# A change to a kernel

A Trainium2 kernel in raw Bass. Each change is traced through the code before it is run; then its result is given, and at the end why.

## The inputs

From the reference program:

~~~python
kernel_name = 'mk_xattn_seq_d1_seqx_r4_e9e1e8'
~~~

The reference program's inputs, by name, type and shape:

~~~text
x: float32 [4, 1024, 256]
ctx_1024: float32 [4, 77, 256]
L0_xattn_Wq: float32 [256, 256]
L0_xattn_Wkv: float32 [512, 256]
L0_xattn_Wo: float32 [256, 256]
L0_xattn_bo: float32 [256]
L0_xattn_ln_q_g: float32 [256]
L0_xattn_ln_q_b: float32 [256]
L0_xattn_ln_kv_g: float32 [256]
L0_xattn_ln_kv_b: float32 [256]
L0_xattn_W1: float32 [1024, 256]
L0_xattn_b1: float32 [1024]
L0_xattn_W2: float32 [256, 1024]
L0_xattn_b2: float32 [256]
~~~

## The kernel

This version passes the check below. Parts that the changes do not touch are left out, as marked.

~~~python
from contextlib import ExitStack
import concourse.bass as bass
from concourse import mybir
F32 = mybir.dt.float32
F32R = mybir.dt.float32r
ALU = mybir.AluOpType
ACT = mybir.ActivationFunctionType
AX = mybir.AxisListType
P = 128
B, NQ, NK, D = 4, 1024, 77, 256
H = 16
HD = D // H
DFF = 4 * D
C = 512
QT = C // P
KT = D // P
FT = DFF // P
NC = B * NQ // C
CPB = NQ // C
HPT = P // HD
NP = H // 2
QPT = P // 32
# ... lines 23 to 25 left out
EPS = 1e-5
GQ, BQ, GKV, BKV, B1 = 0, KT, 2 * KT, 3 * KT, 4 * KT
NPAR = 4 * KT + FT
# ... lines 29 to 32 left out
def first(c):
    return isinstance(c[0], int) and c == (0, 0)
def upto(c, n, k=0):
    i, u = c
    return i * (2 * n) + (n * u + k)
def build(nc, x, ctx_in, wqT, wkvT, woT, w1T, w2T, params, bo_d, b2_d, out):
    x_d = x.rearrange("b (h q p) d -> (b h) p q d", q=QT, p=P)
    out_d = out.rearrange("b (h q p) d -> (b h) p q d", q=QT, p=P)
    es = ExitStack()
    with es:
        def sb(name, shape, dt=F32):
            return es.enter_context(nc.sbuf_tensor(name, shape, dt))
        def sem(name):
            return es.enter_context(nc.semaphore(name))
        wq = [sb(f"wq_{s}", [P, KT, D], F32R) for s in ("hi", "lo")]
        wo = [sb(f"wo_{s}", [P, KT, D], F32R) for s in ("hi", "lo")]
        w1 = [sb(f"w1_{s}", [P, KT, DFF], F32R) for s in ("hi", "lo")]
        w2 = [sb(f"w2_{s}", [P, FT, D], F32R) for s in ("hi", "lo")]
        par = sb("par", [P, NPAR])
        q_bias = sb("q_bias", [P, KT])
        bo_row = sb("bo_row", [P, D])
        b2_row = sb("b2_row", [P, D])
        ident = sb("ident", [P, P])
        head_mask = sb("head_mask", [P, HPT])
        pick = sb("pick", [H, H, NK])
        neg_half = sb("neg_half", [P, QT])
        eps = sb("eps", [P, QT])
        k_split = [sb(f"k_{s}", [P, KT, B * NK], F32R) for s in ("hi", "lo")]
        k_diag = [sb(f"k_diag_{s}", [P, KT, HPT, NK], F32R) for s in ("hi", "lo")]
        k_stack = sb("k_stack", [KROWS, H, NK], F32R)
        v_all = sb("v_all", [NK, B, D])
        v_ones = sb("v_ones", [NK, H, 2, HD])
        xs = [sb(f"x_{u}", [P, QT, D]) for u in range(2)]
        stats = sb("stats", [P, QT, 6])
# ... lines 67 to 72 stand in the diff
        q_stack = sb("q_stack", [KROWS, NP, C], F32R)
        neg_max = sb("neg_max", [P, QT, H])
        neg_max_t = sb("neg_max_t", [H, C], F32R)
        probs = sb("probs", [P, PTR, 2, C])
        o_raw = sb("o_raw", [P, QT, C])
        rsum = sb("rsum", [P, QT, H])
        o_nat = xn
        x2 = [sb(f"x2_{u}", [P, QT, D]) for u in range(2)]
        x2t = [sb(f"x2t_{s}", [P, KT, C], F32R) for s in ("hi", "lo")]
        h_full = sb("h_full", [P, FT, C])
        h = [sb(f"h_{s}", [P, FT, C], F32R) for s in ("hi", "lo")]
        q_stack_v = q_stack[:, :, :].rearrange("p (t g) n -> p t g n", t=KT)
        k_stack_v = k_stack[:, :, :].rearrange("p (t g e) k -> p t g (e k)", t=KT, e=2)
        k_diag_v = [kd[:, :, :, :].rearrange("p t (g e) k -> p t g (e k)", e=2) for kd in k_diag]
        w1_raw = h_full[:, 0:4, :].rearrange("p f n -> p (f n)").rearrange("p (k n) -> p k n", k=KT)
        w2_raw = h_full[:, 4:8, :].rearrange("p f n -> p (f n)").rearrange("p (f n) -> p f n", f=FT)
        pv_flat = probs[:, :, :, :].rearrange("p a b n -> p (a b n)")
        wkv_raw = pv_flat[:, 0:1024].rearrange("p (k n) -> p k n", k=KT)
        wq_raw = pv_flat[:, 1024:1536].rearrange("p (k n) -> p k n", k=KT)
        wo_raw = pv_flat[:, 1536:2048].rearrange("p (k n) -> p k n", k=KT)
        or_flat = o_raw[:, :, :].rearrange("p a n -> p (a n)")
        ctx = or_flat[0:NK, 0:B * D].rearrange("p (b n) -> p b n", b=B)
        ctx_t = or_flat[:, B * D:B * D + KT * B * NK].rearrange("p (k n) -> p k n", k=KT)
        ps = es.enter_context(nc.psum_tensor("ps", [P, 8, 512], F32))
# ... lines 97 to 102 stand in the diff
            ident_zeroed ident_ready mask_set mask_low mask_ready pick_zeroed pick_ready pick_loaded half_set
# ... lines 104 to 110 stand in the diff
            ot_ps rsum_ready o_nat_ready at_ps o_hi_ready o_lo_ready op_ps x2_ready
            x2t_ps x2_hi_ready x2_lo_ready x2b_ready h_ps h_full_ready h_hi_ready h_lo_ready
            y_ps y_ready""".split()
        S = {n: sem(n) for n in names}
        x_loaded = [sem(f"x_loaded_{u}") for u in range(2)]
        out_stored = [sem(f"out_stored_{u}") for u in range(2)]
        block = es.enter_context(nc.Block())
        FIRST = (0, 0)
        Q_DMAS, K_DMAS = 3 * QPT + 1, 3 * QPT
# ... lines 120 to 125 stand in the diff
                down = step(c, -2) if p is None or p >= 2 else None
                nxt = step(c, 1) if p is None or p + 1 < NC else None
# ... lines 128 to 134 stand in the diff
                for u in range(2):
                    phase((i, u))
# ... lines 137 to 139 left out
        def _(sp):
# ... lines 141 to 149 stand in the diff
                if down is not None:
                    i, u = down
                    sp.wait_ge(S["y_ready"], upto(down, 2, 2))
                    sp.dma_start(out_d[i * 2 + u], x2[u][:]).then_inc(out_stored[u], 16)
            def part2(tail, front, up, new_batch):
                if front is None:
                    return
# ... lines 157 to 163 stand in the diff
                                         f32(k_diag_v[s][32 * g:32 * g + 32, :, g, :])
                                         ).then_inc(S["k_stack_loaded"], 16)
                for r, s, ready in ((0, 0, "q_hi_ready"), (2, 0, "q_hi_ready"), (1, 1, "q_lo_ready")):
                    sp.wait_ge(S[ready], upto(front, KT, KT))
                    for g in range(QPT):
                        sp.dma_start(f32(q_stack_v[32 * r:32 * r + 32, :, g, :]), f32(qt[s][32 * g:32 * g + 32, :, :])
                                     ).then_inc(S["q_stack_loaded"], 16)
                sp.wait_ge(S["mt_ready"], upto(front, 1, 1))
                sp.dma_start(f32(q_stack[96:KROWS, :, :]),
                             f32(neg_max_t[:]).unsqueeze(1).broadcast_to([H, NP, C])
                             ).then_inc(S["q_stack_loaded"], 16)
                i, u = step(front, 1)
# ... lines 176 to 181 stand in the diff
        @block.gpsimd
        def _(pool):
            pool.memset(ident[:], 0.0).then_inc(S["ident_zeroed"], 1)
            pool.memset(head_mask[:], 1.0).then_inc(S["mask_set"], 1)
            pool.memset(pick[:], 0.0).then_inc(S["pick_zeroed"], 1)
            pool.memset(neg_half[:], -0.5).then_inc(S["half_set"], 1)
            pool.memset(eps[:], EPS).then_inc(S["half_set"], 1)
            pool.memset(v_ones[:], 1.0).then_inc(S["v_set"], 1)
# ... lines 190 to 193 left out
            pool.affine_select(out=head_mask[:], in_=head_mask[:], compare_op=ALU.is_ge, fill=0.0, base=0,
                               pattern=[[-HD, HPT]], channel_multiplier=1).then_inc(S["mask_low"], 1)
            pool.wait_ge(S["mask_low"], 1)
            pool.affine_select(out=head_mask[:], in_=head_mask[:], compare_op=ALU.is_ge, fill=0.0,
                               base=HD - 1, pattern=[[HD, HPT]], channel_multiplier=-1
                               ).then_inc(S["mask_ready"], 1)
            pool.wait_ge(S["pick_zeroed"], 1)
            pool.affine_select(out=pick[:], in_=pick[:], compare_op=ALU.not_equal, fill=1.0, base=0,
# ... lines 202 to 216 stand in the diff
                                   ALU.add).then_inc(S["xbo_ready"], 1)
# ... lines 218 to 232 stand in the diff
                    pool.wait_ge(S["x2t_ps"], upto(tail, KT, KT))
                    pool.tensor_tensor(x2[u][:], x2[u][:], b2_row[:].unsqueeze(1).broadcast_to([P, QT, D]),
                                       ALU.add).then_inc(S["x2b_ready"], 1)
# ... lines 236 to 253 stand in the diff
                if first(core):
                    act.wait_ge(S["wq_lo_ready"], KT)
                    act.wait_ge(S["wo_lo_ready"], 1)
                for g in range(NP):
                    act.wait_ge(S["st_ps"], upto(core, NP, g + 1))
                    if g >= PTR:
# ... lines 260 to 265 stand in the diff
                        return
                    for f in fs:
                        if f == 0:
                            if first(up):
                                act.wait_ge(S["w1_lo_ready"], 1)
                                act.wait_ge(S["w2_lo_ready"], 1)
                            else:
                                act.wait_ge(S["h_lo_ready"], upto(step(up, -1), FT // 2, FT // 2))
# ... lines 274 to 303 stand in the diff
                        act.wait_ge(S["at_ps"], upto(tail, KT, k + 1))
                        act.activation(xt[0][:, k, :], BANK[AB[k]], ACT.Copy).then_inc(S["o_hi_ready"], 1)
                silu(3, 4, 5, 6, 7)
                if tail is not None:
                    for k in range(KT):
                        act.wait_ge(S["x2t_ps"], upto(tail, KT, k + 1))
                        act.activation(x2t[0][:, k, :], BANK[AB[k]], ACT.Copy).then_inc(S["x2_hi_ready"], 1)
            phases(act, part1, part2)
        @block.vector
        def _(dve):
            dve.wait_ge(S["ctx_loaded"], 16)
            for b in range(B):
# ... lines 316 to 326 stand in the diff
                for q in range(QT):
                    dve.bn_stats(stats[:, q, :], xs[u][:, q, :]).then_inc(S["stats_ready"], 1)
                dve.wait_ge(S["stats_ready"], upto(c, QT, QT))
            def mean_var(c):
                for q in range(QT):
                    dve.bn_aggr(mv[:, q, :], stats[:, q, :]).then_inc(S["mv_ready"], 1)
            def normalise(c):
                _, u = c
                dve.wait_ge(S["rstd_ready"], upto(c, 1, 1))
# ... lines 336 to 356 stand in the diff
                                  ).then_inc(S["wq_hi_ready"], 1)
            for k in range(KT):
                dve.wait_ge(S["wq_hi_ready"], k + 1)
# ... lines 360 to 369 stand in the diff
                t = slice(2 * g, 2 * g + 2)
# ... lines 371 to 373 left out
                dve.tensor_tensor(h[1][:, t, :], h_full[:, t, :], f32(h[0][:, t, :]), ALU.subtract
                                  ).then_inc(S["h_lo_ready"], 1)
            def save_o(c, *js):
                if c is not None:
                    for j in js:
                        dve.wait_ge(S["pv_ps"], upto(c, QT, j + 1))
                        dve.tensor_copy(o_raw[:, j, :], BANK[AB[j % 2]]).then_inc(S["o_raw_ready"], 1)
            def part1(core, down, nxt):
                if nxt is not None:
                    stats_of(nxt)
                if down is not None:
# ... lines 385 to 394 stand in the diff
                    for s in range(2):
                        dve.wait_ge(S["y_ps"], upto(down, 2, s + 1))
                        y = x2[u][:, 2 * s:2 * s + 2, :]
# ... lines 398 to 424 stand in the diff
                        o_v = BANK[AB[q % 2]].rearrange("p (h e d) -> p h e d", h=H, e=2)
                        dve.reciprocal(rsum[:, q, :], o_v[:, :, 1, 0]).then_inc(S["rsum_ready"], 1)
                        dve.wait_ge(S["rsum_ready"], upto(tail, QT, q + 1))
                        dve.tensor_tensor(o_nat[:, q, :].rearrange("p (h d) -> p h d", h=H), o_v[:, :, 0, :],
                                          rsum[:, q, :].unsqueeze(2).broadcast_to([P, H, HD]), ALU.mult
                                          ).then_inc(S["o_nat_ready"], 1)
# ... lines 431 to 448 stand in the diff
                    i, u = tail
                    if not (isinstance(i, int) and i == 0):
                        dve.wait_ge(out_stored[u], i * 16)
                    dve.wait_ge(S["xbo_ready"], upto(tail, 1, 1))
                    for s in range(2):
                        dve.wait_ge(S["op_ps"], upto(tail, 2, s + 1))
                        q = slice(2 * s, 2 * s + 2)
# ... lines 456 to 466 stand in the diff
                    for k in range(KT):
                        dve.wait_ge(S["x2_hi_ready"], upto(tail, KT, k + 1))
                        dve.tensor_tensor(x2t[1][:, k, :], BANK[AB[k]], f32(x2t[0][:, k, :]), ALU.subtract
                                          ).then_inc(S["x2_lo_ready"], 1)
            phases(dve, part1, part2)
        @block.tensor
        def _(pe):
            def turn(dst, src, n=P):
                return pe.transpose(dst, src, ident[0:n, 0:n])
            pe.wait_ge(S["ident_ready"], 1)
            for k in range(KT):
                for b in range(B):
# ... lines 479 to 505 stand in the diff
                if j == 0 and not first(core):
                    pe.wait_ge(S["x2_lo_ready"], upto(step(core, -1), KT, KT))
                if j >= 2:
                    pe.wait_ge(S["o_raw_ready"], upto(core, QT, j - 1))
                pe.wait_ge(S["exp_ready"], upto(core, NP, 2 * j + 2))
                for n in range(4):
                    last = pe.matmul(BANK[AB[j % 2]][32 * n:32 * n + 32, :],
                                     v_ones[:, 4 * j + n, :, :].rearrange("k e d -> k (e d)"),
                                     probs[0:NK, (2 * j + n // 2) % PTR, n % 2, :], start=True, stop=True,
                                     tile_position=(0, 32 * n))
                last.then_inc(S["pv_ps"], 1)
            def part1(core, down, nxt):
                def down_tile(f):
# ... lines 519 to 526 left out
                    for s in range(2):
                        for q in range(2):
                            for n, (a, w) in enumerate(SPLITS):
                                last = pe.matmul(BANK[CD[s]][:, q * D:(q + 1) * D],
# ... lines 531 to 533 left out
                        if f == FT - 1:
                            last.then_inc(S["y_ps"], 1)
                down_tile(0)
                down_tile(1)
                for g in range(NP):
                    if core is not None:
                        if g == 0:
                            pe.wait_ge(S["q_stack_loaded"], upto(core, Q_DMAS * 16, Q_DMAS * 16))
                            if first(core):
                                pe.wait_ge(S["pick_loaded"], 16)
                            if core[1] == 0:
                                pe.wait_ge(S["k_stack_loaded"], core[0] * (K_DMAS * 16) + K_DMAS * 16)
                        if g >= 2:
                            pe.wait_ge(S["exp_ready"], upto(core, NP, g - 1))
                        for e in range(2):
# ... lines 549 to 554 stand in the diff
                        values(core, (g - 3) // 2)
            def part2(tail, front, up, new_batch):
                def up_tiles(*fs):
                    if up is None:
                        return
                    for f in fs:
                        if f == 0:
                            pe.wait_ge(S["x2_lo_ready"], upto(up, KT, KT))
# ... lines 563 to 569 stand in the diff
                        for n, (w, a) in enumerate(SPLITS):
                            for k in range(KT):
                                last = pe.matmul(BANK[CD[f % 2]], w1[w][:, k, f * P:(f + 1) * P], x2t[a][:, k, :],
                                                 start=(n == 0 and k == 0), stop=(n == 2 and k == KT - 1))
                        last.then_inc(S["h_ps"], 1)
                def turn_o(*qs):
                    if tail is None:
                        return
                    for q in qs:
# ... lines 579 to 581 left out
                            pe.wait_ge(S["o_nat_ready"], upto(tail, QT, q - 1))
# ... lines 583 to 630 stand in the diff
                    for k in range(KT):
                        for q in range(QT):
# ... lines 633 to 639 stand in the diff
                    pe.wait_ge(S["o_lo_ready"], upto(tail, KT, KT))
                    for s in range(2):
                        for q in range(2):
                            m = 0
                            for a, w in SPLITS:
                                for k in range(KT):
                                    last = pe.matmul(BANK[AB[s]][:, q * D:(q + 1) * D],
                                                     xt[a][:, k, (2 * s + q) * P:(2 * s + q + 1) * P], wo[w][:, k, :],
                                                     start=(m == 0), stop=(m == 3 * KT - 1))
# ... lines 649 to 665 stand in the diff
                    for k in range(KT):
                        for q in range(QT):
                            last = turn(BANK[AB[k]][:, q * P:(q + 1) * P], x2[u][:, q, k * P:(k + 1) * P])
                        last.then_inc(S["x2t_ps"], 1)
            phases(pe, part1, part2)
def kernel(**inputs):
# ... lines 672 to 679 left out
    arrays = {
        "x": a["x"], "ctx": a["ctx_1024"],
# ... lines 682 to 694 left out
~~~

## The check

Each version is built for the chip and then run in the instruction-level simulator with its race detector on. The run must end, and the outputs must be finite and agree with the reference within bounds. A version can fail by a data race, a semaphore race, a deadlock, NaN or inf, wrong values, a read of memory that it has not written, or a refusal by the build. The simulator fills memory that was never written with NaN and refuses most reads of bytes that still belong to an earlier tile. The race detector takes semaphore waits and drains, with what follows from them, as order. Queue order serves between TensorE's matmuls and transposes, except in the row-tile case below; on another engine it does not order a compute instruction's write after an earlier compute instruction's read, whatever the distance. It also counts as data races, when nothing orders them, two engines on one PSUM bank and 32-partition quadrant, reads included; two matmuls from different row tiles of one tiling mode into one bank and quadrant; and two Pool instructions in which different Q7 cores both read or both write the same 16 partitions, the cores being counted from each operand's start partition. A wait on an engine's compute instruction covers its earlier compute instructions. Most reads of SBUF or PSUM bytes last written under another tensor's name are refused, padding included.

## Change 1, to the kernel above

~~~diff
--- before.py
+++ after.py
@@ -67,6 +67,8 @@
         mv = sb("mv", [P, QT, 2])
         var_eps = sb("var_eps", [P, QT])
         rstd = sb("rstd", [P, QT])
+        ctx_mv = sb("ctx_mv", [NK, B, 2])
+        ctx_rstd = sb("ctx_rstd", [NK, B])
         xn = sb("xn", [P, QT, D])
         xt = [sb(f"xt_{s}", [P, KT, C], F32R) for s in ("hi", "lo")]
         qt = [sb(f"qt_{s}", [P, KT, C], F32R) for s in ("hi", "lo")]
@@ -97,6 +99,7 @@
         PAIR = [ps[:, 0:2, :], ps[:, 2:4, :]]
         BANK = {"A": ps[:, 4, :], "B": ps[:, 5, :], "C": ps[:, 6, :], "D": ps[:, 7, :]}
         AB, CD = "AB", "CD"
+        CD_BANKS = [BANK["C"], BANK["D"]]
         TURNED = [PAIR[0][:, 0, :], PAIR[1][:, 0, :]]
         PROJ = [PAIR[0][:, 1, :], PAIR[1][:, 1, :]]
         names = """ctx_loaded wkv_loaded wq_loaded wo_loaded w1_loaded w2_loaded par_loaded rows_loaded
@@ -104,7 +107,7 @@
             v_set ctx_stats ctx_mv ctx_var ctx_rstd ctx_normed ctx_ps ctx_t_ready
             kd_ps kd_hi_ready kd_lo_ready vd_ps v_ready qb_ps qb_ready wq_hi_ready wq_lo_ready
             wo_hi_ready wo_lo_ready w1_hi_ready w1_lo_ready w2_hi_ready w2_lo_ready
-            k_diag_ready k_stack_loaded v_ones_ready
+            k_diag_hi_ready k_diag_lo_ready k_stack_loaded v_ones_ready
             stats_ready mv_ready var_ready rstd_ready xn_ready xbo_ready
             xt_ps xt_hi_ready xt_lo_ready q_ps q_hi_ready q_lo_ready q_stack_loaded
             s_ps max_ready mt_ps mt_ready st_ps exp_ready pv_ps o_raw_ready
@@ -120,6 +123,8 @@
         SPLITS = ((0, 0), (0, 1), (1, 0))
         def f32(ap):
             return ap.bitcast(F32)
+        def early(front):
+            return front is not None and isinstance(front[0], int) and front in ((0, 1), (1, 0))
         def phases(eng, part1, part2):
             def phase(c, p=None):
                 core = c if p is None or p < NC else None
@@ -128,7 +133,6 @@
                 up = step(c, -1) if p is None or 1 <= p <= NC else None
                 part1(core, down, nxt)
                 part2(core, nxt, up, c[1] == 1)
-            part2(None, FIRST, None, True)
             for p in (0, 1):
                 phase((0, p), p)
             with eng.Fori(1, 3) as i:
@@ -141,9 +145,9 @@
             sp.dma_start(ctx, ctx_in.rearrange("b k d -> k b d")).then_inc(S["ctx_loaded"], 16)
             sp.dma_start(xs[0][:], x_d[0]).then_inc(x_loaded[0], 16)
             sp.dma_start(wq_raw, wqT).then_inc(S["wq_loaded"], 16)
+            sp.dma_start(xs[1][:], x_d[1]).then_inc(x_loaded[1], 16)
             sp.dma_start(w1_raw, w1T).then_inc(S["w1_loaded"], 16)
             sp.dma_start(w2_raw, w2T).then_inc(S["w2_loaded"], 16)
-            sp.dma_start(xs[1][:], x_d[1]).then_inc(x_loaded[1], 16)
             sp.wait_ge(S["pick_ready"], 1)
             sp.dma_start(f32(k_stack[96:KROWS, :, :]), pick[:]).then_inc(S["pick_loaded"], 16)
             def part1(core, down, nxt):
@@ -157,7 +161,8 @@
                 if tail is not None:
                     sp.wait_ge(S["st_ps"], upto(tail, NP, NP))
                 if new_batch:
-                    sp.wait_ge(S["k_diag_ready"], front[0] * 4 + 4)
+                    sp.wait_ge(S["k_diag_hi_ready"], front[0] * KT + KT)
+                    sp.wait_ge(S["k_diag_lo_ready"], front[0] * KT + KT)
                     for r, s in enumerate((0, 0, 1)):
                         for g in range(QPT):
                             sp.dma_start(f32(k_stack_v[32 * r:32 * r + 32, :, g, :]),
@@ -176,6 +181,7 @@
                 if tail is not None and not (isinstance(i, int) and i * 2 + u >= NC):
                     sp.wait_ge(S["x2_ready"], upto(tail, 2, 2))
                     sp.dma_start(xs[u][:], x_d[i * 2 + u]).then_inc(x_loaded[u], 16)
+            part2(None, FIRST, None, True)
             phases(sp, part1, part2)
             for u in range(2):
                 sp.wait_ge(out_stored[u], 16 * (NC // 2))
@@ -202,15 +208,16 @@
                                pattern=[[-1, H], [0, NK]], channel_multiplier=1).then_inc(S["pick_ready"], 1)
             pool.wait_ge(S["half_set"], 2)
             pool.wait_ge(S["ctx_mv"], B)
-            pool.tensor_scalar(var_eps[0:NK, :], mv[0:NK, :, 1], EPS, None, ALU.add).then_inc(S["ctx_var"], 1)
+            pool.tensor_scalar(var_eps[0:NK, :], ctx_mv[:, :, 1], EPS, None, ALU.add).then_inc(S["ctx_var"], 1)
             pool.wait_ge(S["ctx_var"], 1)
-            pool.tensor_tensor(rstd[0:NK, :], var_eps[0:NK, :], neg_half[0:NK, :], ALU.pow
+            pool.tensor_tensor(ctx_rstd[:], var_eps[0:NK, :], neg_half[0:NK, :], ALU.pow
                                ).then_inc(S["ctx_rstd"], 1)
             def norm(c):
                 pool.wait_ge(S["mv_ready"], upto(c, QT, QT))
                 pool.tensor_tensor(var_eps[:], mv[:, :, 1], eps[:], ALU.add).then_inc(S["var_ready"], 1)
                 pool.wait_ge(S["var_ready"], upto(c, 1, 1))
                 pool.tensor_tensor(rstd[:], var_eps[:], neg_half[:], ALU.pow).then_inc(S["rstd_ready"], 1)
+            def add_bo(c):
                 pool.wait_ge(S["xn_ready"], upto(c, QT, QT))
                 _, u = c
                 pool.tensor_tensor(xs[u][:], xs[u][:], bo_row[:].unsqueeze(1).broadcast_to([P, QT, D]),
@@ -218,15 +225,32 @@
             def lo(dst, raw, hi, ready, done):
                 pool.wait_ge(S[ready], 1)
                 pool.tensor_tensor(dst, raw, hi, ALU.subtract).then_inc(S[done], 1)
+            def spread_keys(s, b):
+                for t in range(KT):
+                    kd = f32(k_split[s][:, t, bass.ds(b * NK, NK)])
+                    pool.tensor_tensor(k_diag[s][:, t, :, :], kd.unsqueeze(1).broadcast_to([P, HPT, NK]),
+                                       head_mask[:].unsqueeze(2).broadcast_to([P, HPT, NK]), ALU.mult
+                                       ).then_inc(S[("k_diag_hi_ready", "k_diag_lo_ready")[s]], 1)
+            norm(FIRST)
+            pool.wait_ge(S["mask_ready"], 1)
+            pool.wait_ge(S["kd_lo_ready"], KT)
+            spread_keys(1, 0)
             pool.wait_ge(S["rows_loaded"], 32)
-            norm(FIRST)
             lo(wo[1][:], wo_raw, f32(wo[0][:]), "wo_hi_ready", "wo_lo_ready")
             norm((0, 1))
+            add_bo(FIRST)
             lo(w1[1][:], w1_raw, f32(w1[0][:]), "w1_hi_ready", "w1_lo_ready")
             lo(w2[1][:], w2_raw, f32(w2[0][:]), "w2_hi_ready", "w2_lo_ready")
+            add_bo((0, 1))
             def part1(core, down, nxt):
                 if nxt is not None and not (isinstance(nxt[0], int) and nxt[0] == 0):
                     norm(nxt)
+                    add_bo(nxt)
+                if nxt is not None and nxt[1] == 0:
+                    pool.wait_ge(S["s_ps"], upto(core, QT * KT, QT * KT))
+                    pool.wait_ge(S["k_stack_loaded"], nxt[0] * (K_DMAS * 16))
+                    spread_keys(0, nxt[0])
+                    spread_keys(1, nxt[0])
             def part2(tail, front, up, new_batch):
                 if tail is not None:
                     _, u = tail
@@ -236,18 +260,38 @@
             phases(pool, part1, part2)
         @block.scalar
         def _(act):
+            act.dma_start(par[:], params).then_inc(S["par_loaded"], 16)
             act.dma_start(wkv_raw, wkvT).then_inc(S["wkv_loaded"], 16)
-            act.dma_start(par[:], params).then_inc(S["par_loaded"], 16)
             act.dma_start(wo_raw, woT).then_inc(S["wo_loaded"], 16)
             act.dma_start(bo_row[:], bo_d).then_inc(S["rows_loaded"], 16)
             act.dma_start(b2_row[:], b2_d).then_inc(S["rows_loaded"], 16)
+            def place_values(b):
+                act.activation(v_ones[:, :, 0, :],
+                               v_all[:, bass.ds(b, 1), :].rearrange("k o (h d) -> k (o h) d", d=HD), ACT.Copy
+                               ).then_inc(S["v_ones_ready"], 1)
+            def turned_hi(c, banks):
+                for k in range(KT):
+                    act.wait_ge(S["xt_ps"], upto(c, KT, k + 1))
+                    act.activation(xt[0][:, k, :], banks[k], ACT.Copy).then_inc(S["xt_hi_ready"], 1)
+            def queries_hi(c, banks):
+                for t in range(KT):
+                    act.wait_ge(S["q_ps"], upto(c, KT, t + 1))
+                    act.activation(qt[0][:, t, :], banks[t], ACT.Identity, bias=q_bias[:, t:t + 1]
+                                   ).then_inc(S["q_hi_ready"], 1)
+            turned_hi(FIRST, TURNED)
+            act.wait_ge(S["qb_ready"], 1)
+            queries_hi(FIRST, PROJ)
+            act.wait_ge(S["wo_loaded"], 16)
+            act.activation(wo[0][:], wo_raw, ACT.Copy).then_inc(S["wo_hi_ready"], 1)
             for b in range(B):
                 act.wait_ge(S["vd_ps"], b + 1)
-                act.activation(v_all[:, b, :], BANK["AB"[b % 2]][0:NK, 0:D], ACT.Copy).then_inc(S["v_ready"], 1)
-            def weights_hi():
-                for w, raw, name in ((wo, wo_raw, "wo"), (w1, w1_raw, "w1"), (w2, w2_raw, "w2")):
-                    act.wait_ge(S[name + "_loaded"], 16)
-                    act.activation(w[0][:], raw, ACT.Copy).then_inc(S[name + "_hi_ready"], 1)
+                act.activation(v_all[:, b, :], BANK[AB[b % 2]][0:NK, 0:D], ACT.Copy).then_inc(S["v_ready"], 1)
+            act.wait_ge(S["v_set"], 1)
+            act.wait_ge(S["v_ready"], B)
+            place_values(0)
+            for w, raw, name in ((w1, w1_raw, "w1"), (w2, w2_raw, "w2")):
+                act.wait_ge(S[name + "_loaded"], 16)
+                act.activation(w[0][:], raw, ACT.Copy).then_inc(S[name + "_hi_ready"], 1)
             def part1(core, down, nxt):
                 if core is None:
                     return
@@ -260,6 +304,10 @@
                         act.wait_ge(S["pv_ps"], upto(core, QT, (g - PTR) // 2 + 1))
                     act.activation(probs[0:NK, g % PTR, :, :], PAIR[g % 2][0:NK], ACT.Exp, scale=SCALE
                                    ).then_inc(S["exp_ready"], 1)
+                    if early(nxt) and g == 1:
+                        turned_hi(nxt, CD_BANKS)
+                    if early(nxt) and g == 5:
+                        queries_hi(nxt, CD_BANKS)
             def part2(tail, front, up, new_batch):
                 def silu(*fs):
                     if up is None:
@@ -274,30 +322,14 @@
                         act.wait_ge(S["h_ps"], upto(up, FT, f + 1))
                         act.activation(h_full[:, f, :], BANK[CD[f % 2]], ACT.Silu,
                                        bias=par[:, B1 + f:B1 + f + 1]).then_inc(S["h_full_ready"], 1)
-                if front is not None:
-                    if new_batch:
-                        b = front[0]
-                        if tail is None:
-                            act.wait_ge(S["v_set"], 1)
-                            act.wait_ge(S["v_ready"], B)
-                        else:
-                            act.wait_ge(S["pv_ps"], upto(tail, QT, QT))
-                        act.activation(v_ones[:, :, 0, :],
-                                       v_all[:, bass.ds(b, 1), :].rearrange("k o (h d) -> k (o h) d", d=HD), ACT.Copy
-                                       ).then_inc(S["v_ones_ready"], 1)
-                    for k in range(KT):
-                        act.wait_ge(S["xt_ps"], upto(front, KT, k + 1))
-                        act.activation(xt[0][:, k, :], TURNED[k], ACT.Copy).then_inc(S["xt_hi_ready"], 1)
+                if front is not None and new_batch:
+                    act.wait_ge(S["pv_ps"], upto(tail, QT, QT))
+                    place_values(front[0])
+                if front is not None and not early(front):
+                    turned_hi(front, TURNED)
                 silu(0, 1)
-                if front is not None:
-                    if tail is None:
-                        act.wait_ge(S["qb_ready"], 1)
-                    for t in range(KT):
-                        act.wait_ge(S["q_ps"], upto(front, KT, t + 1))
-                        act.activation(qt[0][:, t, :], PROJ[t], ACT.Identity, bias=q_bias[:, t:t + 1]
-                                       ).then_inc(S["q_hi_ready"], 1)
-                if tail is None and front is not None:
-                    weights_hi()
+                if front is not None and not early(front):
+                    queries_hi(front, PROJ)
                 silu(2)
                 if tail is not None:
                     for k in range(KT):
@@ -316,11 +348,7 @@
                 dve.bn_stats(stats[0:NK, b, :], ctx[:, b, :]).then_inc(S["ctx_stats"], 1)
             for b in range(B):
                 dve.wait_ge(S["ctx_stats"], b + 1)
-                dve.bn_aggr(mv[0:NK, b, :], stats[0:NK, b, :]).then_inc(S["ctx_mv"], 1)
-            dve.wait_ge(S["ctx_rstd"], 1)
-            for b in range(B):
-                dve.tensor_scalar(ctx[:, b, :], ctx[:, b, :], mv[0:NK, b, 0:1], rstd[0:NK, b:b + 1],
-                                  ALU.subtract, ALU.mult).then_inc(S["ctx_normed"], 1)
+                dve.bn_aggr(ctx_mv[:, b, :], stats[0:NK, b, :]).then_inc(S["ctx_mv"], 1)
             def stats_of(c):
                 i, u = c
                 dve.wait_ge(x_loaded[u], i * 16 + 16)
@@ -336,21 +364,36 @@
                 for q in range(QT):
                     dve.tensor_scalar(xn[:, q, :], xs[u][:, q, :], mv[:, q, 0:1], rstd[:, q:q + 1],
                                       ALU.subtract, ALU.mult).then_inc(S["xn_ready"], 1)
+            def turned_lo(c, banks, k):
+                dve.wait_ge(S["xt_hi_ready"], upto(c, KT, k + 1))
+                dve.tensor_tensor(xt[1][:, k, :], banks[k], f32(xt[0][:, k, :]), ALU.subtract
+                                  ).then_inc(S["xt_lo_ready"], 1)
+            def queries_lo(c, banks, t):
+                dve.wait_ge(S["q_hi_ready"], upto(c, KT, t + 1))
+                dve.scalar_tensor_tensor(out=qt[1][:, t, :], in0=banks[t], scalar=q_bias[:, t:t + 1],
+                                         in1=f32(qt[0][:, t, :]), op0=ALU.add, op1=ALU.subtract
+                                         ).then_inc(S["q_lo_ready"], 1)
+            def find_max(c, q):
+                for t in range(KT):
+                    dve.wait_ge(S["s_ps"], upto(c, QT * KT, KT * q + t + 1))
+                    dve.tensor_reduce(neg_max[:, q, HPT * t:HPT * t + HPT].rearrange("p (a h) -> p a h", a=2),
+                                      PAIR[t][:, :, 0:HPT // 2 * NK].rearrange("p a (h k) -> p a h k", k=NK),
+                                      AX.X, ALU.max, negate=True).then_inc(S["max_ready"], 1)
+            def turned_max(c):
+                dve.wait_ge(S["mt_ps"], upto(c, 1, 1))
+                dve.tensor_copy(neg_max_t[:], TURNED[0][0:H, :]).then_inc(S["mt_ready"], 1)
             stats_of(FIRST)
             mean_var(FIRST)
+            dve.wait_ge(S["ctx_rstd"], 1)
+            for b in range(B):
+                dve.tensor_scalar(ctx[:, b, :], ctx[:, b, :], ctx_mv[:, b, 0:1], ctx_rstd[:, b:b + 1],
+                                  ALU.subtract, ALU.mult).then_inc(S["ctx_normed"], 1)
+            normalise(FIRST)
             dve.wait_ge(S["par_loaded"], 16)
             for k in range(KT):
                 dve.wait_ge(S["ctx_ps"], k + 1)
                 dve.tensor_scalar(ctx_t[:, k, :], BANK[AB[k]][:, 0:B * NK], par[:, GKV + k:GKV + k + 1],
                                   par[:, BKV + k:BKV + k + 1], ALU.mult, ALU.add).then_inc(S["ctx_t_ready"], 1)
-            normalise(FIRST)
-            for t in range(KT):
-                dve.wait_ge(S["kd_ps"], t + 1)
-                dve.tensor_copy(k_split[0][:, t, :], BANK[CD[t]][:, 0:B * NK]).then_inc(S["kd_hi_ready"], 1)
-            for t in range(KT):
-                dve.wait_ge(S["kd_hi_ready"], t + 1)
-                dve.tensor_tensor(k_split[1][:, t, :], BANK[CD[t]][:, 0:B * NK], f32(k_split[0][:, t, :]),
-                                  ALU.subtract).then_inc(S["kd_lo_ready"], 1)
             dve.wait_ge(S["wq_loaded"], 16)
             for k in range(KT):
                 dve.tensor_scalar(wq[0][:, k, :], wq_raw[:, k, :], par[:, GQ + k:GQ + k + 1], None, ALU.mult
@@ -360,10 +403,28 @@
                 dve.scalar_tensor_tensor(out=wq[1][:, k, :], in0=wq_raw[:, k, :], scalar=par[:, GQ + k:GQ + k + 1],
                                          in1=f32(wq[0][:, k, :]), op0=ALU.mult, op1=ALU.subtract
                                          ).then_inc(S["wq_lo_ready"], 1)
+            for k in range(KT):
+                turned_lo(FIRST, TURNED, k)
             dve.wait_ge(S["qb_ps"], 1)
-            dve.tensor_copy(q_bias[:], BANK["C"][:, 0:KT]).then_inc(S["qb_ready"], 1)
+            dve.tensor_copy(q_bias[:], BANK["A"][:, 0:KT]).then_inc(S["qb_ready"], 1)
+            for t in range(KT):
+                dve.wait_ge(S["kd_ps"], t + 1)
+                dve.tensor_copy(k_split[0][:, t, :], BANK[CD[t]][:, 0:B * NK]).then_inc(S["kd_hi_ready"], 1)
+            for t in range(KT):
+                dve.wait_ge(S["kd_hi_ready"], t + 1)
+                dve.tensor_tensor(k_split[1][:, t, :], BANK[CD[t]][:, 0:B * NK], f32(k_split[0][:, t, :]),
+                                  ALU.subtract).then_inc(S["kd_lo_ready"], 1)
             dve.wait_ge(S["mask_ready"], 1)
-            dve.wait_ge(S["kd_lo_ready"], KT)
+            for t in range(KT):
+                kd = f32(k_split[0][:, t, 0:NK])
+                dve.tensor_tensor(k_diag[0][:, t, :, :], kd.unsqueeze(1).broadcast_to([P, HPT, NK]),
+                                  head_mask[:].unsqueeze(2).broadcast_to([P, HPT, NK]), ALU.mult
+                                  ).then_inc(S["k_diag_hi_ready"], 1)
+            for t in range(KT):
+                queries_lo(FIRST, PROJ, t)
+            for q in range(QT):
+                find_max(FIRST, q)
+            turned_max(FIRST)
             def split_h(c, g):
                 if g == 0 and not first(c):
                     dve.wait_ge(S["y_ps"], upto(step(c, -1), 2, 2))
@@ -385,10 +446,17 @@
                     split_h(down, 3)
                 if nxt is not None:
                     mean_var(nxt)
+                if early(nxt):
+                    normalise(nxt)
+                    for k in range(KT):
+                        turned_lo(nxt, CD_BANKS, k)
                 save_o(core, 0)
-                if nxt is not None:
+                if nxt is not None and not early(nxt):
                     normalise(nxt)
                 save_o(core, 1)
+                if early(nxt):
+                    for t in range(KT):
+                        queries_lo(nxt, CD_BANKS, t)
                 if down is not None:
                     _, u = down
                     dve.wait_ge(S["x2b_ready"], upto(down, 1, 1))
@@ -398,27 +466,10 @@
                         dve.tensor_tensor(y, BANK[CD[s]].rearrange("p (q d) -> p q d", q=2), y, ALU.add
                                           ).then_inc(S["y_ready"], 1)
             def part2(tail, front, up, new_batch):
-                def find_max(q):
-                    for t in range(KT):
-                        dve.wait_ge(S["s_ps"], upto(front, QT * KT, KT * q + t + 1))
-                        dve.tensor_reduce(neg_max[:, q, HPT * t:HPT * t + HPT].rearrange("p (a h) -> p a h", a=2),
-                                          PAIR[t][:, :, 0:HPT // 2 * NK].rearrange("p a (h k) -> p a h k", k=NK),
-                                          AX.X, ALU.max, negate=True).then_inc(S["max_ready"], 1)
-                if front is not None:
-                    if new_batch:
-                        b = front[0]
-                        for s in range(2):
-                            for t in range(KT):
-                                kd = f32(k_split[s][:, t, bass.ds(b * NK, NK)])
-                                dve.tensor_tensor(k_diag[s][:, t, :, :], kd.unsqueeze(1).broadcast_to([P, HPT, NK]),
-                                                  head_mask[:].unsqueeze(2).broadcast_to([P, HPT, NK]), ALU.mult
-                                                  ).then_inc(S["k_diag_ready"], 1)
                 for k in range(KT):
                     save_o(tail, 2 + k)
-                    if front is not None:
-                        dve.wait_ge(S["xt_hi_ready"], upto(front, KT, k + 1))
-                        dve.tensor_tensor(xt[1][:, k, :], TURNED[k], f32(xt[0][:, k, :]), ALU.subtract
-                                          ).then_inc(S["xt_lo_ready"], 1)
+                    if front is not None and not early(front):
+                        turned_lo(front, TURNED, k)
                 if tail is not None:
                     for q in range(QT):
                         dve.wait_ge(S["ot_ps"], upto(tail, QT, q + 1))
@@ -431,18 +482,18 @@
                 if up is not None:
                     split_h(up, 0)
                 if front is not None:
-                    for t in range(KT):
-                        dve.wait_ge(S["q_hi_ready"], upto(front, KT, t + 1))
-                        dve.scalar_tensor_tensor(out=qt[1][:, t, :], in0=PROJ[t], scalar=q_bias[:, t:t + 1],
-                                                 in1=f32(qt[0][:, t, :]), op0=ALU.add, op1=ALU.subtract
-                                                 ).then_inc(S["q_lo_ready"], 1)
+                    if early(front):
+                        find_max(front, 0)
+                    else:
+                        for t in range(KT):
+                            queries_lo(front, PROJ, t)
                 if tail is not None:
                     for k in range(KT):
                         dve.wait_ge(S["o_hi_ready"], upto(tail, KT, k + 1))
                         dve.tensor_tensor(xt[1][:, k, :], BANK[AB[k]], f32(xt[0][:, k, :]), ALU.subtract
                                           ).then_inc(S["o_lo_ready"], 1)
                 if front is not None:
-                    find_max(0)
+                    find_max(front, 1 if early(front) else 0)
                 if up is not None:
                     split_h(up, 1)
                 if tail is not None:
@@ -456,11 +507,9 @@
                         dve.tensor_tensor(x2[u][:, q, :], BANK[AB[s]].rearrange("p (q d) -> p q d", q=2),
                                           xs[u][:, q, :], ALU.add).then_inc(S["x2_ready"], 1)
                 if front is not None:
-                    find_max(1)
-                    find_max(2)
-                    find_max(3)
-                    dve.wait_ge(S["mt_ps"], upto(front, 1, 1))
-                    dve.tensor_copy(neg_max_t[:], TURNED[0][0:H, :]).then_inc(S["mt_ready"], 1)
+                    for q in range(2 if early(front) else 1, QT):
+                        find_max(front, q)
+                    turned_max(front)
                 if up is not None:
                     split_h(up, 2)
                 if tail is not None:
@@ -479,27 +528,65 @@
                     pe.wait_ge(S["ctx_normed"], b + 1)
                     last = turn(BANK[AB[k]][:, b * NK:(b + 1) * NK], ctx[:, b, k * P:(k + 1) * P], NK)
                 last.then_inc(S["ctx_ps"], 1)
+            def turn_x(c, banks, k):
+                pe.wait_ge(S["xn_ready"], upto(c, QT, QT))
+                for q in range(QT):
+                    last = turn(banks[k][:, q * P:(q + 1) * P], xn[:, q, k * P:(k + 1) * P])
+                last.then_inc(S["xt_ps"], 1)
+            def project_q(c, banks):
+                pe.wait_ge(S["xt_lo_ready"], upto(c, KT, KT))
+                for t in range(KT):
+                    for n, (w, a) in enumerate(SPLITS):
+                        for k in range(KT):
+                            last = pe.matmul(banks[t], wq[w][:, k, t * P:(t + 1) * P], xt[a][:, k, :],
+                                             start=(n == 0 and k == 0), stop=(n == 2 and k == KT - 1))
+                    last.then_inc(S["q_ps"], 1)
+            def scores(c, q, new_batch):
+                for t in range(KT):
+                    if q > 0:
+                        pe.wait_ge(S["max_ready"], upto(c, QT * KT, KT * (q - 1) + t + 1))
+                    else:
+                        pe.wait_ge(S["q_lo_ready"], upto(c, KT, t + 1))
+                        if new_batch:
+                            pe.wait_ge(S["k_diag_hi_ready"], c[0] * KT + t + 1)
+                    for a in range(2):
+                        last = pe.matmul(PAIR[t][:, a, 0:HPT // 2 * NK], qt[0][:, t, q * P:(q + 1) * P],
+                                         k_diag[0][:, t, HPT // 2 * a:HPT // 2 * (a + 1), :],
+                                         start=True, stop=True)
+                    last.then_inc(S["s_ps"], 1)
+            def turn_max(c):
+                pe.wait_ge(S["max_ready"], upto(c, QT * KT, QT * KT))
+                for q in range(QT):
+                    last = turn(TURNED[0][0:H, q * P:(q + 1) * P], neg_max[:, q, :])
+                last.then_inc(S["mt_ps"], 1)
+            for k in range(KT):
+                turn_x(FIRST, TURNED, k)
             pe.wait_ge(S["ctx_t_ready"], KT)
+            pe.wait_ge(S["wq_loaded"], 16)
+            pe.wait_ge(S["par_loaded"], 16)
+            for t in range(KT):
+                for k in range(KT):
+                    last = pe.matmul(BANK["A"][:, t:t + 1], wq_raw[:, k, t * P:(t + 1) * P],
+                                     par[:, BQ + k:BQ + k + 1], start=(k == 0), stop=(k == KT - 1))
+            last.then_inc(S["qb_ps"], 1)
             pe.wait_ge(S["wkv_loaded"], 16)
             for t in range(KT):
                 for k in range(KT):
                     last = pe.matmul(BANK[CD[t]][:, 0:B * NK], wkv_raw[:, k, t * P:(t + 1) * P], ctx_t[:, k, :],
                                      start=(k == 0), stop=(k == KT - 1))
                 last.then_inc(S["kd_ps"], 1)
-            for b in range(B):
-                if b >= 2:
-                    pe.wait_ge(S["v_ready"], b - 1)
+            pe.wait_ge(S["wq_lo_ready"], KT)
+            project_q(FIRST, PROJ)
+            pe.wait_ge(S["qb_ready"], 1)
+            for q in range(QT):
+                scores(FIRST, q, True)
+                if q >= 2:
+                    pe.wait_ge(S["v_ready"], q - 1)
                 for k in range(KT):
-                    last = pe.matmul(BANK[AB[b % 2]][0:NK, 0:D], ctx_t[:, k, b * NK:(b + 1) * NK],
+                    last = pe.matmul(BANK[AB[q % 2]][0:NK, 0:D], ctx_t[:, k, q * NK:(q + 1) * NK],
                                      wkv_raw[:, k, D:2 * D], start=(k == 0), stop=(k == KT - 1))
                 last.then_inc(S["vd_ps"], 1)
-            pe.wait_ge(S["wq_loaded"], 16)
-            pe.wait_ge(S["kd_lo_ready"], KT)
-            for t in range(KT):
-                for k in range(KT):
-                    last = pe.matmul(BANK["C"][:, t:t + 1], wq_raw[:, k, t * P:(t + 1) * P],
-                                     par[:, BQ + k:BQ + k + 1], start=(k == 0), stop=(k == KT - 1))
-            last.then_inc(S["qb_ps"], 1)
+            turn_max(FIRST)
             def values(core, j):
                 if j == 0 and core[1] == 0:
                     pe.wait_ge(S["v_ones_ready"], core[0] + 1)
@@ -549,6 +636,11 @@
                             last = pe.matmul(PAIR[g % 2][0:NK, e, :], k_stack[:, 2 * g + e, :], q_stack[:, g, :],
                                              start=True, stop=True)
                         last.then_inc(S["st_ps"], 1)
+                    if early(nxt) and g == 1:
+                        for k in range(KT):
+                            turn_x(nxt, CD_BANKS, k)
+                    if early(nxt) and g == 5:
+                        project_q(nxt, CD_BANKS)
                     if g + 2 < FT:
                         down_tile(g + 2)
                     if core is not None and g % 2 == 1 and g >= 3:
@@ -563,7 +655,9 @@
                             if first(up):
                                 pe.wait_ge(S["w1_lo_ready"], 1)
                         if f < 2:
-                            if not first(up):
+                            if first(up):
+                                pe.wait_ge(S["q_lo_ready"], upto((1, 0), KT, KT))
+                            else:
                                 pe.wait_ge(S["y_ready"], upto(step(up, -1), 2, f + 1))
                         else:
                             pe.wait_ge(S["h_full_ready"], upto(up, FT, f - 1))
@@ -583,48 +677,27 @@
                         for j in range(QT):
                             last = turn(BANK[AB[q % 2]][:, j * P:(j + 1) * P], o_raw[:, j, q * P:(q + 1) * P])
                         last.then_inc(S["ot_ps"], 1)
-                def scores(q):
-                    if front is None:
-                        return
-                    for t in range(KT):
-                        if q > 0:
-                            pe.wait_ge(S["max_ready"], upto(front, QT * KT, KT * (q - 1) + t + 1))
-                        else:
-                            pe.wait_ge(S["q_lo_ready"], upto(front, KT, t + 1))
-                            if new_batch:
-                                pe.wait_ge(S["k_diag_ready"], front[0] * 4 + t + 1)
-                        for a in range(2):
-                            last = pe.matmul(PAIR[t][:, a, 0:HPT // 2 * NK], qt[0][:, t, q * P:(q + 1) * P],
-                                             k_diag[0][:, t, HPT // 2 * a:HPT // 2 * (a + 1), :],
-                                             start=True, stop=True)
-                        last.then_inc(S["s_ps"], 1)
-                def turn_x(k):
-                    if front is None:
-                        return
-                    if tail is not None:
-                        pe.wait_ge(S["exp_ready"], upto(tail, NP, NP - 1 + k))
-                    pe.wait_ge(S["xn_ready"], upto(front, QT, QT))
-                    for q in range(QT):
-                        last = turn(TURNED[k][:, q * P:(q + 1) * P], xn[:, q, k * P:(k + 1) * P])
-                    last.then_inc(S["xt_ps"], 1)
-                turn_x(0)
+                def front_scores(*qs):
+                    if front is not None:
+                        for q in qs:
+                            scores(front, q, new_batch)
+                turned = front is None or early(front)
+                if not turned:
+                    pe.wait_ge(S["exp_ready"], upto(tail, NP, NP - 1))
+                    turn_x(front, TURNED, 0)
                 if tail is not None:
                     values(tail, 3)
-                turn_x(1)
+                if not turned:
+                    pe.wait_ge(S["exp_ready"], upto(tail, NP, NP))
+                    turn_x(front, TURNED, 1)
                 up_tiles(0)
                 turn_o(0, 1)
                 up_tiles(1)
+                if turned:
+                    front_scores(0)
                 turn_o(2, 3)
-                if front is not None:
-                    if tail is None:
-                        pe.wait_ge(S["wq_lo_ready"], KT)
-                    pe.wait_ge(S["xt_lo_ready"], upto(front, KT, KT))
-                    for t in range(KT):
-                        for n, (w, a) in enumerate(SPLITS):
-                            for k in range(KT):
-                                last = pe.matmul(PROJ[t], wq[w][:, k, t * P:(t + 1) * P], xt[a][:, k, :],
-                                                 start=(n == 0 and k == 0), stop=(n == 2 and k == KT - 1))
-                        last.then_inc(S["q_ps"], 1)
+                if not turned:
+                    project_q(front, PROJ)
                 up_tiles(2)
                 if tail is not None:
                     pe.wait_ge(S["o_nat_ready"], upto(tail, QT, QT))
@@ -633,7 +706,7 @@
                             last = turn(BANK[AB[k]][:, q * P:(q + 1) * P], o_nat[:, q, k * P:(k + 1) * P])
                         last.then_inc(S["at_ps"], 1)
                 up_tiles(3)
-                scores(0)
+                front_scores(1 if turned else 0)
                 if tail is not None:
                     if first(tail):
                         pe.wait_ge(S["wo_lo_ready"], 1)
@@ -649,17 +722,15 @@
                                     m += 1
                         last.then_inc(S["op_ps"], 1)
                 up_tiles(4)
-                scores(1)
+                if not turned:
+                    front_scores(1)
                 up_tiles(5)
-                scores(2)
+                front_scores(2)
                 up_tiles(6)
-                scores(3)
+                front_scores(3)
                 up_tiles(7)
                 if front is not None:
-                    pe.wait_ge(S["max_ready"], upto(front, QT * KT, QT * KT))
-                    for q in range(QT):
-                        last = turn(TURNED[0][0:H, q * P:(q + 1) * P], neg_max[:, q, :])
-                    last.then_inc(S["mt_ps"], 1)
+                    turn_max(front)
                 if tail is not None:
                     pe.wait_ge(S["x2_ready"], upto(tail, 2, 2))
                     _, u = tail
~~~

### Trace

1. The diff, in order.
- New SBUF `ctx_mv` [NK,B,2] and `ctx_rstd` [NK,B]. `stats` and `var_eps` stay shared between the context and x.
- `CD_BANKS` names banks C and D. `k_diag_ready` is split into `k_diag_hi_ready` and `k_diag_lo_ready`. `early(front)` is true for (0,1) and (1,0).
- `phases` loses its prologue `part2(None, FIRST, None, True)`. SP calls it itself, and the other engines write the prologue out.
- SP: the `xs[1]` load moves earlier, and the k_diag waits become two.
- Pool: the context variance goes through `ctx_mv` and `ctx_rstd`. `norm` is split from `add_bo`. `spread_keys` writes `k_diag`.
- ACT: the prologue is written out, and early turned/query copies read banks C and D.
- DVE: the wait on `ctx_rstd` moves behind `stats_of(FIRST)` and `mean_var(FIRST)`. Key splitting moves later, and k_diag hi of batch 0 stays on DVE.
- PE: the prologue is reordered, the q_bias product moves from bank C to A, and early work sits at g == 1 and g == 5. `up_tiles` gains a wait on q_lo.

2. Space. `ctx_mv` adds 32 bytes per partition and `ctx_rstd` adds 16. Growth is small.

3. Context statistics on DVE. Is `stats` free when x statistics are written? The new order is:
- `bn_stats(stats[0:NK, b, :], ctx...)` for b = 0..3, counting `ctx_stats` to 4.
- For b = 0..3, `wait_ge(S["ctx_stats"], b + 1)` and then `bn_aggr(ctx_mv[:, b, :], stats[0:NK, b, :])`, counting `ctx_mv` to 4.
- `stats_of(FIRST)`: `dve.wait_ge(x_loaded[0], 16)`, then `bn_stats(stats[:, q, :], xs[0][:, q, :])` for q = 0..3.

The write for q = 3 covers partitions 0..127 of slot 3, and the aggregate for b = 3 reads partitions 0..76 of slot 3. The wait between them, `x_loaded[0]`, is raised by an SP load that depends on nothing on DVE. The last earlier wait, `ctx_stats >= 4`, covers the four bn_stats, so the write-after-write pair is ordered. It does not cover any aggregate.

Before the change, `dve.wait_ge(S["ctx_rstd"], 1)` stood between them. Pool raised `ctx_rstd` after `pool.wait_ge(S["ctx_mv"], B)`, so it covered all four aggregates. That wait now stands after `mean_var(FIRST)`. The check says DVE queue order does not order a write after an earlier read, so slots 0..3 each make an unordered pair. The Trainium skill also says of the Vector engine that the flush after each op is a start-to-start gap and not a data-visibility fence. This is a finding on every schedule.

4. Pool, `var_eps`: is the same wait missed there? Pool runs `tensor_scalar(var_eps[0:NK, :], ctx_mv...)`, waits `ctx_var >= 1`, and runs `tensor_tensor(ctx_rstd[:], var_eps[0:NK, :], ..., pow)`. After the unrelated pick and mask work comes `norm(FIRST)`, which waits `mv_ready >= 4` and writes `var_eps[:]`. Formerly `mv_ready` was raised after DVE had waited on `ctx_rstd`, so the wait covered the pow. Now `mean_var(FIRST)` precedes that wait, and `mv_ready = 4` says nothing about the pow. The pow reads `var_eps[0:NK]` and the next add overwrites it, with no wait on `ctx_rstd` on Pool. Start partitions are both 0, so each core meets its own partitions, but queue order on Pool is not accepted for a write after a read either. This is a second unordered pair of the same kind.

5. `mv` and `rstd`. `mean_var(FIRST)` writes `mv`, which the context no longer uses. `norm((0,1))` waits `mv_ready >= 8`. DVE raises that in phase 0, after `normalise(FIRST)`, so overwriting `rstd` is covered. `mv` is rewritten after DVE's wait on `xt_hi_ready`, which follows PE's wait on `xn_ready`. No fault appears in either.

6. Deadlock in the prologue. PE turns ctx, then x (needs xn 4), then waits `ctx_t_ready`. DVE normalises ctx, normalises x, and then writes ctx_t, which needs `par_loaded` and `ctx_ps`. PE computes q_bias into A, keys into C and D, and queries into PROJ after `wq_lo_ready` 2 and `xt_lo_ready` 2. ACT gives xt hi, then waits `qb_ready`. DVE reaches `qb_ps` after `turned_lo`. At q = 2 PE waits `v_ready >= 1`, which ACT gives after `vd_ps >= 1` from q = 0. Pool's `norm((0,1))` waits for phase 0 on DVE, and nothing in the DVE prologue needs Pool work behind that point. No cycle forms.

7. k_diag. Batch 0: DVE raises hi to 2 and Pool raises lo to 2. SP waits for 2 and 2. Batch 1, in phase (0,1): Pool waits `s_ps >= 16` and `k_stack_loaded >= 192`, which is 12 DMAs times 16. The hi readers on PE and the SP copies are done by then, and hi and lo both go to 4. For the middle trip, nxt = (i+1, 0), the wait is (i+1)·192, which keeps the pattern. At p = 7 `nxt` is None. The move of hi increments from DVE to Pool is ordered behind SP's wait through `k_stack_loaded`.

8. Early banks. In phases 0 and 1 `down` is None, so C and D are free. At g = 1 PE waits xn 8, which covers the DVE key splits that read C and D. At g = 5 it waits `xt_lo_ready`. First `up` is (0,0) in phase 1, and `f < 2` waits `q_lo_ready >= 6`, which is upto((1,0),2,2) = 4 + 2. ACT and DVE reads of one bank are chained by `xt_hi_ready` and `q_hi_ready`.

9. Bank A. q_bias is written after `ctx_t_ready >= 2` and read by DVE. PE waits `qb_ready` before value products reuse A. Closed by that line.

10. Weighing. Splitting `mv` and `rstd` freed those two names, but `stats` and `var_eps` were left shared while the covering wait moved away. The `stats` pair is met first, at the first x statistics, and is certain on every schedule. The `var_eps` pair follows. Values would probably be right in order of issue, so the forecast is a data race report and not wrong numbers.

Verdict before the run: it fails with a data race (chance of passing: 6 in 100).

### Result

The version failed with a data race.

~~~text
RaceCondition: Single-core race (core 0)
WRITE(stats) without proper synchronization with prior op READ(stats) which is DVE instruction #5, but this WRITE is only synchronized with DVE instructions through #4.
Prior Instruction I-904 : DVE BNStatsAggregate wait:S[ctx_stats]>=1 out=[dt.float32@ctx_mv_set:[[8, 77], [1, 2]]] in=[dt.float32@stats_set:[[24, 77], [1, 6]]]  update:S[ctx_mv]++1
Current Instruction I-912 : DVE BNStats wait:S[x_loaded_0]>=16 out=[dt.float32@stats_set:[[24, 128], [1, 6]]] in=[dt.float32@x_0_set:[[1024, 128], [1, 256]]]  update:S[stats_ready]++1
~~~

## Trying a fix

Step 3 found this: DVE #5, I-904, is the b = 0 `bn_aggr`, while I-912, the first x `bn_stats`, is covered only through #4. Step 4's `var_eps` pair on Pool is the same slip. Each needs a wait on its last reader's semaphore before the overwrite.

~~~diff
--- before.py
+++ after.py
@@ -232,4 +232,5 @@
                                        head_mask[:].unsqueeze(2).broadcast_to([P, HPT, NK]), ALU.mult
                                        ).then_inc(S[("k_diag_hi_ready", "k_diag_lo_ready")[s]], 1)
+            pool.wait_ge(S["ctx_rstd"], 1)
             norm(FIRST)
             pool.wait_ge(S["mask_ready"], 1)
@@ -383,4 +384,5 @@
                 dve.wait_ge(S["mt_ps"], upto(c, 1, 1))
                 dve.tensor_copy(neg_max_t[:], TURNED[0][0:H, :]).then_inc(S["mt_ready"], 1)
+            dve.wait_ge(S["ctx_mv"], B)
             stats_of(FIRST)
             mean_var(FIRST)
~~~

`ctx_mv` reaches B = 4 only after all four aggregates, so every slot of `stats` is free. `ctx_rstd` reaches 1 after the pow, so `norm(FIRST)` may overwrite `var_eps`. Each engine waits on its own earlier instructions, which brings no cycle, no new count and no space. The separate tensors and the early order stay. The remaining risk is a further race in the reordered banks or keys; tracing them shows a covering wait for each. Chance of passing: 86 in 100.

The patched version passed the check.

The run confirms that no reported fault remains with both waits in place; the patched version was not run on a chip. `dve.wait_ge(S["ctx_mv"], B)` cures the `stats` race. The Pool wait closes the `var_eps` pair by the code, but no run tested it alone. Given up is only the freedom of the first x statistics and `norm(FIRST)` to start before those readers complete. The early work stays.

## Why change 1 failed

The deciding rule is the check's: on an engine other than TensorE, queue order does not order a compute instruction's write after an earlier compute instruction's read. Before the change, `dve.wait_ge(S["ctx_rstd"], 1)` ahead of `stats_of(FIRST)` protected both buffers.

Chip harm is unclear. The Trainium skill's VectorE page measures stale same-engine reads after writes. That does not settle this write after a read.

The trace in hindsight. The forecast of a data race was right. Step 3 decided it: the last wait "covers the four bn_stats" and "does not cover any aggregate". The failing run settles that pair only.

Step 4 has one false detail: "After the unrelated pick and mask work comes `norm(FIRST)`". The printed mask and pick instructions stand before the context variance, and no Pool instruction is printed between the pow and `norm(FIRST)`. Its finding on `var_eps` holds by the code. It was never run as a failure of its own.

The counts 16 and 192 in step 7 and 8 and 6 in step 8 hold. Step 7's p = 7 rests partly on left-out loop lines.

To carry over. When a wait is moved later, list every shared buffer whose earlier readers it covered, directly or through another engine's wait. Then check that each next write is still ordered after those readers, by a wait that covers them or by another order that the check accepts.
